# Splitting node features once into a DRAM table of high and low parts, and gathering both parts straight into the matmul operand

A Trainium2 kernel in raw Bass, reviewed for correctness before it was run.

## The reference

~~~python
import numpy as np
import jax
import jax.numpy as jnp
def _softmax(x, axis=-1):
    return jax.nn.softmax(x, axis=axis)
def _gelu(x):
    return jax.nn.gelu(x, approximate=True)
def _silu(x):
    return jax.nn.silu(x)
def _sigmoid(x):
    return jax.nn.sigmoid(x)
def _layernorm(x, axis=-1, eps=1e-05):
    m = jnp.mean(x, axis=axis, keepdims=True)
    v = jnp.var(x, axis=axis, keepdims=True)
    return (x - m) / jnp.sqrt(v + eps)
def _scatter_add(tgt, idx, src, axis=0):
    return tgt.at[idx].add(src)
def _segment_sum(src, seg, n):
    return jax.ops.segment_sum(src, seg, n)
kernel_name = 'mk_gnn_resnorm_d1_gnn_r8_1375a5'
def setup_inputs(seed: int=0):
    np.random.seed(seed)
    _w = jnp.asarray
    def _rec_inputs():
        import jax
        import jax.numpy as jnp
        _gk = jax.random.key(seed)
        x = -0.000202 + 1 * jax.random.normal(jax.random.fold_in(_gk, 1), (6250, 128), jnp.float32)
        _s = jax.random.randint(jax.random.fold_in(_gk, 2), (50000,), 0, 6250, jnp.int32)
        _d = jax.random.randint(jax.random.fold_in(_gk, 3), (50000,), 0, 6250, jnp.int32)
        _loop = jnp.arange(6250, dtype=jnp.int32)
        src = jnp.concatenate([_s, _d, _loop])
        dst = jnp.concatenate([_d, _s, _loop])
        _o = jnp.argsort(dst, stable=True)
        src = src[_o]
        dst = dst[_o]
        edge_type_40 = jax.random.randint(jax.random.fold_in(_gk, 13), (106250,), 0, 40, jnp.int32)
        return (x, src, dst, edge_type_40)
    x, src, dst, edge_type_40 = _rec_inputs()
    def _L0_gnn_setup():
        import jax, jax.numpy as jnp
        import numpy as np
        N, E, D, R = (6250, 200000, 128, 40)
        DIFFUSION_STEPS = 1
        key = jax.random.key(seed)
        ks = jax.random.split(key, 8)
        return {'h': jax.random.normal(ks[0], (N, D), dtype=jnp.float32), 'rFeatures': jax.random.normal(ks[1], (R, D), dtype=jnp.float32), 'relation_weights': jax.random.normal(ks[2], (R, D, D), dtype=jnp.float32) * (1.0 / np.sqrt(D)), 'loop_weight': jax.random.normal(ks[3], (D, D), dtype=jnp.float32) * (1.0 / np.sqrt(D)), 'norm': jax.random.uniform(ks[4], (N, 1), dtype=jnp.float32), 'edge_src': jax.random.randint(ks[5], (E,), 0, N, dtype=jnp.int32), 'edge_dst': jax.random.randint(ks[6], (E,), 0, N, dtype=jnp.int32), 'edge_type': jax.random.randint(ks[7], (E,), 0, R, dtype=jnp.int32)}
    _L0_gnn_all = _L0_gnn_setup()
    _L0_gnn_in = {k: v for k, v in _L0_gnn_all.items() if k in ('rFeatures', 'relation_weights', 'loop_weight')}
    del _L0_gnn_all
    return {'x': x, 'src': src, 'dst': dst, 'edge_type_40': edge_type_40, 'L0_gnn_rFeatures': _L0_gnn_in['rFeatures'], 'L0_gnn_relation_weights': _L0_gnn_in['relation_weights'], 'L0_gnn_loop_weight': _L0_gnn_in['loop_weight']}
def reference(x, src, dst, edge_type_40, L0_gnn_rFeatures, L0_gnn_relation_weights, L0_gnn_loop_weight):
    import jax
    import jax.numpy as jnp
    def _L0_gnn_ref(h, rFeatures, relation_weights, loop_weight, norm, edge_src, edge_dst, edge_type):
        import jax, jax.numpy as jnp
        import numpy as np
        N, E, D, R = (6250, 200000, 128, 40)
        DIFFUSION_STEPS = 1
        n, d = h.shape
        r = relation_weights.shape[0]
        seg = edge_dst.astype(jnp.int32) * r + edge_type.astype(jnp.int32)
        for _ in range(DIFFUSION_STEPS):
            S = jax.ops.segment_sum(h[edge_src], seg, num_segments=n * r).reshape(n, r, d)
            cnt = jax.ops.segment_sum(jnp.ones(edge_src.shape, h.dtype), seg, num_segments=n * r).reshape(n, r)
            agg = jnp.einsum('nrd,rdf->nf', S, relation_weights) + cnt @ rFeatures
            h = agg * norm
        h = jax.nn.relu(h + h @ loop_weight)
        return h
    deg = jnp.maximum(jax.ops.segment_sum(jnp.ones(dst.shape, jnp.float32), dst, num_segments=6250), 1.0)
    deg_isqrt = deg ** (-0.5)
    x = _layernorm(x + _L0_gnn_ref(x, L0_gnn_rFeatures, L0_gnn_relation_weights, L0_gnn_loop_weight, deg_isqrt[:, None], src, dst, edge_type_40), axis=-1)
    return x
_drawn_inputs = setup_inputs
def setup_inputs(seed=0):
    import zlib
    import numpy as np
    out = dict(_drawn_inputs(seed))
    spreads = {}
    factors = {}
    for name, (base, spread) in spreads.items():
        noise = np.random.default_rng([zlib.crc32(name.encode()), seed]).standard_normal(out[name].shape)
        drawn = base * np.exp(spread * noise) if base else spread * noise
        out[name] = jnp.asarray(drawn.astype(out[name].dtype))
    for name, factor in factors.items():
        out[name] = (out[name] * factor).astype(out[name].dtype)
    return out
~~~

## The kernel before

This version passed the check below.

Parts that the change does not touch are left out, as marked.

~~~python
from contextlib import ExitStack
import concourse.bass as bass
from concourse import mybir
ALU = mybir.AluOpType
AX = mybir.AxisListType
F32 = mybir.dt.float32
BF16 = mybir.dt.bfloat16
FP16 = mybir.dt.float16
I32 = mybir.dt.int32
F32R = mybir.dt.float32r
P = 128
N, E, D, R = 6250, 106250, 128, 40
EPS = 1e-05
BANK = 512
BLOCK = P
BLOCKS = -(-N // BLOCK)
LAST_ROWS = N - (BLOCKS - 1) * BLOCK
TPB = 17
TILES = BLOCKS * TPB
FULL = E // P
REST = E - FULL * P
assert TILES * P >= E
WIN = 12
COLS = R + 1
SEGS = 4
SEG = BLOCK + WIN
AHEAD = 5
COLS_T = TILES + TPB
POS = 20
POS_LOAD = 4
ROUND_SHIFT = 10
ROUND_MULT = -(-(1 << ROUND_SHIFT) // SEGS)
assert all(b * ROUND_MULT >> ROUND_SHIFT == b // SEGS for b in range(BLOCKS + 1))
HOTS = 9
HALF = 8
HALVES = [range(0, HALF), range(HALF, TPB)]
BANKS = 6
REUSE = 5
assert AHEAD >= REUSE
PAIR = 2
assert HALF % PAIR == 0
SAFE = 10
SUMS_FROM = 13
SUMS_LATE = 12
LAST_LATE = 8
LAST_SUMS_FROM = 11
LAST_SHARE = 3
FIN_LAST_AT = 10
FIN_AT, DEG_AT = 8, 16
LN_STEPS = 9
W_LOAD = 5
W_LOADS = R // W_LOAD + 1
CHECKS = 7
CLEARS = range(0, 1), range(1, 2)
USED = -(-E // P)
RAW = 2 * TPB
GROUPS = -(-TPB // 2)
LAST = BLOCKS - 1
FREE_W = 25
G_NODES = 448
G_CHUNKS = BLOCKS * BLOCK // G_NODES
G_RELS = 4
G_GROUPS = R // G_RELS
G_SETUP = 2
G_STEPS = 3 + R + 3 * G_CHUNKS
assert G_CHUNKS * G_NODES == BLOCKS * BLOCK and G_GROUPS * G_RELS == R
PARTS = 2
assert USED > LAST * TPB + SUMS_FROM and R % W_LOAD == 0 and FREE_W % W_LOAD == 0
def bank_of(k):
    return k % BANKS
assert all(bank_of(k) != bank_of(n % TPB) for k in range(TPB) for n in range(k + 1, k + REUSE))
def hot_of(k):
    return HOTS - 1 if k == TPB - 1 else k % (HOTS - 1)
def build(nc, x, src_main, src_rest, dst_main, dst_rest, type_main, type_rest, r_features, relation_w, loop_w, out):
    with ExitStack() as ctx:
        def sb(name, shape, dt):
            return ctx.enter_context(nc.sbuf_tensor(name, shape, dt))
        def psum(name, shape, dt=F32):
            return ctx.enter_context(nc.psum_tensor(name, shape, dt))
        def sem(name):
            return ctx.enter_context(nc.semaphore(name))
        w = sb("w", [P, COLS, D], F32)
        loop = sb("loop", [P, D], F32)
        ident = sb("ident", [P, P], F32)
        ones = sb("ones", [P, P], F32)
        src = sb("src", [P, COLS_T], I32)
        dst_f = sb("dst_f", [P, COLS_T], F32)
        typ_f = sb("typ_f", [P, COLS_T], F32)
        rel_f = sb("rel_f", [P, COLS_T], F32)
        key_f = sb("key_f", [P, COLS_T], F32)
        pos = sb("pos", [1, BLOCKS * POS], I32)
        iota = sb("iota", [P, R * WIN], FP16)
        ring = sb("ring", [P, COLS, SEGS * SEG], F32)
        def pieces(flat):
            at = 0
            while True:
                cols = yield (flat[:, at - cols:at] if at else None)
                at += cols
                assert at <= flat.shape[1]
        def pieces_in(flat):
            made = pieces(flat)
            next(made)
            return made.send
        piece = pieces_in(w[:, 0:FREE_W, :].rearrange("p r d -> p (r d)"))
        dst, typ = (piece(COLS_T).bitcast(I32) for _ in range(2))
        head, head_next, head_seg, head_off, head_gap, blk_i, rounds, pos_2d = (
            piece(POS)[0:BLOCKS].bitcast(I32) for _ in range(8))
        after = piece(TILES)
        iota_i = piece(R * WIN).bitcast(I32)
# ... lines 110 to 112 left out
        broken_sum = sb("broken_sum", [1, 1], F32)
        general = sb("general", [1, 4], I32)
        piece = pieces_in(ring[:].rearrange("p r n -> p (r n)"))
        g_agg, g_cnt = piece(BLOCKS * BLOCK), piece(BLOCKS * BLOCK)
        g_rows, g_rows_t, g_msg, g_type = (piece(P) for _ in range(4))
        g_hot, g_mask, g_from = piece(G_NODES), piece(R), piece(G_CHUNKS)
        g_src = sb("g_src", [P, 1], I32)
        raw = sb("raw", [P, RAW, D], F32)
        rows = sb("rows", [P, TPB, PARTS, D], F32R)
        hot = sb("hot", [P, HOTS, R * WIN], F32R)
        hot_node = sb("hot_node", [P, TPB, WIN], BF16)
        hot_type = sb("hot_type", [P, TPB, P], BF16)
        cnt_last = sb("cnt_last", [P, LAST_ROWS], F32)
        agg_sb = sb("agg_sb", [P, BLOCK], F32)
        cnt_sb = sb("cnt_sb", [P, BLOCK], F32)
        deg = sb("deg", [P, 1], F32)
        deg_root = sb("deg_root", [P, 1], F32)
        var_eps = sb("var_eps", [P, 1], F32)
        var_root = sb("var_root", [P, 1], F32)
        norm = sb("norm", [P, 1], F32)
        h_sb = sb("h_sb", [P, D], F32)
        x_blk = sb("x_blk", [P, D], F32)
        y_sb = sb("y_sb", [P, D], F32)
        y_sum = sb("y_sum", [P, 1], F32)
        y_mid = sb("y_mid", [P, D], F32)
        y_sq = sb("y_sq", [P, D], F32)
        rstd = sb("rstd", [P, 1], F32)
        out_sb = sb("out_sb", [P, D], F32)
        banks = [psum(f"win_ps{b}", [P, BANK]) for b in range(BANKS)]
        win_ps = [b[:, 0:COLS * WIN].rearrange("p (r n) -> p r n", n=WIN) for b in banks]
        agg_ps = psum("agg_ps", [P, BLOCK])
        fin_ps = psum("fin_ps", [P, D + 1])
        last_agg_ps = banks[3][:, 0:LAST_ROWS]
        last_fin_ps = banks[4][:, 0:D + 1]
        g_prod_ps = banks[5]
# ... lines 148 to 154 left out
        heads_loaded = sem("heads_loaded")
        w_loaded = sem("w_loaded")
        loop_loaded = sem("loop_loaded")
        loop_done = sem("loop_done")
        padded = sem("padded")
        iota_done = sem("iota_done")
        const_done = sem("const_done")
        zeros_done = sem("zeros_done")
        types_padded = sem("types_padded")
        high_done = sem("high_done")
        low_done = sem("low_done")
        meta = sem("meta")
        lo_spread = sem("lo_spread")
        pos_done = sem("pos_done")
        pos_ready = sem("pos_ready")
        ring_zero = sem("ring_zero")
        broken_done = sem("broken_done")
        broken_summed = sem("broken_summed")
        path_known = sem("path_known")
# ... lines 174 to 179 left out
        g_parts = sem("g_parts")
        gathered = [sem(f"gathered{k}") for k in range(TPB)]
        types_ready = sem("types_ready")
        hot_ready = sem("hot_ready")
        tile_done = sem("tile_done")
        copied = sem("copied")
        added = sem("added")
# ... lines 187 to 195 left out
        last_counted = sem("last_counted")
        def at_least(eng, s, v):
            if not isinstance(v, int) or v > 0:
                eng.wait_ge(s, v)
        def known(i, low):
            return not isinstance(i, int) or i >= low
        def known_less(i, high):
            return not isinstance(i, int) or i < high
        def seg_start(eng, block):
            if isinstance(block, int):
                return block % SEGS * SEG
            return eng.snap((block % SEGS) * SEG, min_val=0, max_val=(SEGS - 1) * SEG)
        def clear_ring(copy, segs):
            for s in segs:
                copy(ring[:, :, s * SEG:s * SEG + WIN], zeros[:])
                ins = copy(ring[:, :, s * SEG + BLOCK:(s + 1) * SEG], zeros[:])
            ins.then_inc(ring_zero, 1)
        def tiles_of(i):
            return min(TPB, USED - i * TPB) if isinstance(i, int) else TPB
        def group_of(t):
            return t // TPB * GROUPS + t % TPB // 2
        def pair_ahead(i, k):
            j = k // 2 + 1
            return (i, j) if j < GROUPS else (i + 1, 0)
        def pair_rows(i, j):
            n = min(2 * j + 2, tiles_of(i)) - 2 * j
            at = slice(2 * j, 2 * j + n)
            if isinstance(i, int):
                start = i % 2 * TPB + 2 * j
                return at, raw[:, start:start + n]
            start = (i % 2) * TPB + 2 * j
            return at, raw[:, bass.ds(start, n)]
        def window(eng, regs, i, k):
            if k % POS_LOAD == 0:
                n = min(POS_LOAD, TPB - k)
                at = i * POS + k
                eng.load(regs[k:k + n], pos[0:1, at:at + n] if isinstance(i, int) else pos[0:1, bass.ds(at, n)])
            return eng.snap(regs[k], min_val=0, max_val=SEGS * SEG - WIN)
        def path(eng, in_order, in_general):
            eng.wait_ge(path_known, 1)
            which = eng.alloc_register(f"path_{eng.engine.name}")
            eng.load(which, general[0:1, 0:1])
            with eng.If_eq(which, 0):
                in_order()
            with eng.Else():
                in_general()
        def g_tiles(tile):
            def loop_on(eng):
                tile(0)
                with eng.Fori(1, TILES) as t:
                    tile(t)
            return loop_on
        def column(t):
            return slice(t, t + 1) if isinstance(t, int) else bass.ds(t, 1)
        def nodes(c):
            return slice(c * BLOCK, (c + 1) * BLOCK) if isinstance(c, int) else bass.ds(c * BLOCK, BLOCK)
        def g_finish(eng, step):
            step(3, False, False, False, True)
            with eng.Fori(4, BLOCKS + 1) as i:
                step(i, False, False, False, True)
            for i in range(BLOCKS + 1, BLOCKS + 3):
                step(i, False, False, False, True)
        block = ctx.enter_context(nc.Block())
        @block.sync
        def _(sp):
            sp.dma_start(src[:, 0:TPB], src_main[:, 0:TPB]).then_inc(first_src_loaded, 16)
            for t, main in ((dst, dst_main), (typ, type_main)):
                sp.dma_start(t[:, 0:FULL], main).then_inc(edges_loaded, 16)
            sp.wait_ge(padded, 1)
            for t, rest in ((dst, dst_rest), (typ, type_rest)):
                sp.dma_start(t[0:REST, FULL:FULL + 1], rest).then_inc(edges_loaded, 16)
            sp.dma_start(src[:, TPB:FULL], src_main[:, TPB:FULL]).then_inc(src_loaded, 16)
            sp.dma_start(src[0:REST, FULL:FULL + 1], src_rest).then_inc(src_loaded, 16)
            sp.dma_start(loop[:], loop_w).then_inc(loop_loaded, 16)
            sp.dma_start(x_blk[:], x[0:P, :]).then_inc(x_blk_loaded, 16)
            sp.wait_ge(const_done, 1)
            sp.dma_start(w[0:R, R, :], r_features).then_inc(w_loaded, 16)
            sp.wait_ge(pos_done, 1)
            sp.dma_start(pos[:].rearrange("o (b k) -> o b k", k=POS)[:, :, 0:TPB], pos_2d[:, 0:TPB]).then_inc(pos_ready, 16)
            w_v = relation_w.rearrange("r d f -> d r f")
            for r in range(FREE_W, R, W_LOAD):
                sp.dma_start(w[:, r:r + W_LOAD, :], w_v[:, r:r + W_LOAD]).then_inc(w_loaded, 16)
            sp.wait_ge(pos_ready, 16)
            for r in range(0, FREE_W, W_LOAD):
                sp.dma_start(w[:, r:r + W_LOAD, :], w_v[:, r:r + W_LOAD]).then_inc(w_loaded, 16)
            sp.wait_ge(src_loaded, 2 * 16)
            def in_order():
                pass
            def g_load(t):
                if not isinstance(t, int):
                    sp.wait_ge(g_step, t * G_STEPS + G_SETUP)
                sp.dma_start(g_src[:], src[:, column(t)]).then_inc(g_idx, 16)
            path(sp, in_order, lambda: g_tiles(g_load)(sp))
        @block.gpsimd
        def _(pool):
            nc.gpsimd.memset(src[:, FULL:], 0)
            nc.gpsimd.memset(typ[:, FULL:], 0)
            nc.gpsimd.memset(dst[:, FULL:], N).then_inc(padded, 1)
# ... lines 294 to 298 left out
            nc.gpsimd.iota(iota_i, pattern=[[1, R * WIN]], base=0, channel_multiplier=0)
            nc.gpsimd.iota(blk_i, pattern=[[0, POS]], base=0, channel_multiplier=1).then_inc(iota_done, 1)
            pool.wait_ge(const_done, 1)
            nc.gpsimd.affine_select(out=ident[:], in_=ident[:], compare_op=ALU.not_equal, fill=1.0, base=0,
                                    pattern=[[-1, P]], channel_multiplier=1).then_inc(const_done, 1)
            def gather(t):
                i, k = divmod(t, TPB)
                if i:
                    pool.wait_ge(gathered[k], i * 16)
                if t >= RAW:
                    pool.wait_ge(low_done, group_of(t - RAW) + 1)
                n = min(P, E - t * P)
                pool.indirect_dma_start(
                    raw[0:n, t % RAW], None, x, bass.IndirectOffsetOnAxis(ap=src[0:n, t:t + 1], axis=0)).then_inc(
                        gathered[k], 16)
            pool.wait_ge(first_src_loaded, 16)
            for t in range(TPB):
                gather(t)
            def in_order():
                pool.wait_ge(src_loaded, 2 * 16)
                for t in range(TPB, USED):
                    gather(t)
            def g_gather():
                pool.indirect_dma_start(g_rows, None, x, bass.IndirectOffsetOnAxis(ap=g_src[:], axis=0)).then_inc(
                    g_gathered, 16)
            def in_general():
                for k in range(TPB):
                    pool.wait_ge(gathered[k], 16)
                pool.wait_ge(g_step, G_SETUP)
                pool.wait_ge(g_idx, 16)
                g_gather()
                want, then = (pool.alloc_register(f"g_want{n}") for n in range(2))
                pool.reg_mov(then, 2 * 16)
                with pool.Fori(1, TILES):
                    pool.reg_mov(want, then)
                    pool.wait_ge(g_idx, want)
                    pool.reg_add(then, want, 16)
                    g_gather()
            path(pool, in_order, in_general)
        @block.scalar
        def _(act):
            act.wait_ge(padded, 2)
            for t, skip in ((head, 0), (head_next, 1)):
                whole_blocks, more = divmod(FULL - skip, TPB)
                act.dma_start(t[0:whole_blocks, 0:TPB], dst_main[0, skip:skip + whole_blocks * TPB].rearrange(
                    "(b k) -> b k", k=TPB)).then_inc(heads_loaded, 16)
                act.dma_start(t[whole_blocks:whole_blocks + 1, 0:more], dst_main[
                    0:1, skip + whole_blocks * TPB:FULL]).then_inc(heads_loaded, 16)
                act.dma_start(t[whole_blocks:whole_blocks + 1, more:more + 1], dst_rest[0:1, :]).then_inc(heads_loaded, 16)
            act.wait_ge(zeros_done, 1)
            clear_ring(nc.scalar.copy, CLEARS[1])
            def high(i, j):
                at, whole = pair_rows(i, j)
                for k in range(at.start, at.stop):
                    act.wait_ge(gathered[k], (i + 1) * 16)
                nc.scalar.copy(rows[:, at, 0], whole).then_inc(high_done, 1)
            regs = [act.alloc_register(f"act_pos{k}") for k in range(TPB)]
            def step(i, tiles, sums, late, fin):
                if tiles and isinstance(i, int):
                    act.wait_ge(pos_ready, 16)
                for k in range(TPB):
                    if tiles and k < tiles_of(i):
                        t = i * TPB + k
                        if k % 2 == 0:
                            ahead, j = pair_ahead(i, k)
                            if known_less(ahead, BLOCKS) and 2 * j < tiles_of(ahead):
                                high(ahead, j)
                        if k == 0:
                            if isinstance(i, int) and i == 0:
                                act.wait_ge(ring_zero, len(CLEARS))
                            if known(i, 1):
                                act.wait_ge(cleared, i)
                        start = window(act, regs, i, k)
                        act.wait_ge(tile_done, t + 1)
                        at_least(act, copied, t)
                        nc.scalar.copy(ring[:, :, bass.ds(start + 1, WIN - 1)],
                                       win_ps[bank_of(k)][:, :, 1:WIN]).then_inc(copied, 1)
                    if late and k == 8:
                        c = i - 2
                        if known(i, 3):
                            act.wait_ge(merged, i - 2)
                        at_least(act, fin_done, c)
                        if not tiles or not known(i, 3):
                            act.wait_ge(copied, min(i * TPB, USED))
                            act.wait_ge(added, min(i * TPB, USED))
                        s = seg_start(act, c)
                        nc.scalar.copy(cnt_sb[:], ring[:, R, bass.ds(s, BLOCK)] if not isinstance(s, int) else
                                       ring[:, R, s:s + BLOCK]).then_inc(agg_ready, 1)
                    if late and k == (SUMS_LATE - 1 if known_less(i, LAST) else LAST_LATE):
                        act.wait_ge(sums_done, i - 1)
                        nc.scalar.copy(agg_sb[:], agg_ps[:]).then_inc(agg_ready, 1)
                    if fin:
                        c = i - 3
# ... lines 392 to 406 left out
            def g_turn(t):
                act.wait_ge(g_turned, t + 1)
                nc.scalar.copy(g_rows_t, g_turn_ps).then_inc(g_copied, 1)
            def g_finish_step(i, tiles, sums, late, fin):
                c = i - 3
                act.wait_ge(g_step, G_SETUP + TILES * G_STEPS)
                at_least(act, fin_done, c)
                nc.scalar.copy(cnt_sb[:], g_cnt[:, nodes(c)]).then_inc(agg_ready, 1)
                act.wait_ge(sums_done, c + 1)
                nc.scalar.copy(agg_sb[:], agg_ps[:]).then_inc(agg_ready, 1)
                step(i, tiles, sums, late, fin)
            def in_general():
# ... lines 419 to 433 left out
            def drain():
                s = seg_start(act, LAST - 1)
                act.wait_ge(merged, LAST - 1)
                act.wait_ge(fin_done, LAST - 1)
                nc.scalar.copy(cnt_sb[:], ring[:, R, s:s + BLOCK]).then_inc(agg_ready, 1)
                root_of_degree(LAST - 2)
                act.wait_ge(merged, LAST)
                s = seg_start(act, LAST)
                nc.scalar.copy(cnt_last[:], ring[:, R, s:s + LAST_ROWS]).then_inc(agg_ready, 1)
                next_x(LAST - 2)
                root_and_store(LAST - 2)
                act.wait_ge(sums_done, LAST)
                nc.scalar.copy(agg_sb[:], agg_ps[:]).then_inc(agg_ready, 1)
                root_of_degree(LAST - 1)
                next_x(LAST - 1)
                root_and_store(LAST - 1)
                root_of_degree(LAST)
                act.wait_ge(sums_done, LAST + 1)
                nc.scalar.copy(agg_sb[:, 0:LAST_ROWS], last_agg_ps).then_inc(agg_ready, 1)
                root_and_store(LAST)
            def in_order():
                high(0, 0)
                run(act, step)
                drain()
            path(act, in_order, in_general)
            act.wait_ge(stored, BLOCKS * 16)
        @block.vector
        def _(dve):
            done = [0]
            def chain(ins):
                done[0] += 1
# ... lines 465 to 496 left out
            nc.vector.tensor_copy(worst[0:1, 3:4], head[0:1, 0:1])
            chain(nc.vector.tensor_tensor(rounds[:, tiles], head_seg[:, tiles], blk_i[:, tiles], ALU.subtract))
            nc.vector.tensor_reduce(worst[0:BLOCKS, 4:5], rounds[:, tiles], AX.X, ALU.max)
            nc.vector.tensor_reduce(worst[0:BLOCKS, 5:6], rounds[:, tiles], AX.X, ALU.min)
            chain(nc.vector.tensor_reduce(worst[0:BLOCKS, 6:7], rounds[:, SAFE:TPB], AX.X, ALU.min))
            for n, (op, limit) in enumerate(((ALU.is_lt, 0), (ALU.is_gt, 0), (ALU.is_gt, WIN - 1), (ALU.is_gt, WIN - 1),
                                             (ALU.is_gt, 1), (ALU.is_lt, -1), (ALU.is_lt, 0))):
                ins = nc.vector.tensor_scalar(broken[:, n:n + 1], worst[:, n:n + 1], float(limit), None, op)
            ins.then_inc(broken_done, 1)
            dve.wait_ge(broken_summed, 1)
            chain(nc.vector.reduce_sum(broken_sum[:], broken_ps, AX.X))
            nc.vector.tensor_copy(general[0:1, 0:1], broken_sum[:]).then_inc(path_known, 1)
            nc.vector.scalar_tensor_tensor(out=head_off[:, tiles], in0=head_seg[:, tiles], scalar=float(SEG),
                                           in1=head_off[:, tiles], op0=ALU.mult, op1=ALU.add)
            chain(nc.vector.tensor_scalar(rounds[:, tiles], head_seg[:, tiles], float(ROUND_MULT), None, ALU.mult))
            chain(nc.vector.tensor_scalar(rounds[:, tiles], rounds[:, tiles], ROUND_SHIFT, None, ALU.arith_shift_right))
            nc.vector.scalar_tensor_tensor(out=pos_2d[:, tiles], in0=rounds[:, tiles], scalar=-float(SEGS * SEG),
                                           in1=head_off[:, tiles], op0=ALU.mult, op1=ALU.add).then_inc(pos_done, 1)
            dve.wait_ge(const_done, 2)
            dve.wait_ge(loop_loaded, 16)
            nc.vector.tensor_tensor(loop[:], loop[:], ident[:], ALU.add).then_inc(loop_done, 1)
            regs = [dve.alloc_register(f"dve_pos{k}") for k in range(TPB)]
            def low(i, j):
                at, whole = pair_rows(i, j)
                dve.wait_ge(high_done, i * GROUPS + j + 1)
                nc.vector.tensor_tensor(rows[:, at, 1], whole, rows[:, at, 0].bitcast(F32), ALU.subtract).then_inc(low_done, 1)
            def one_hot(t, buffer):
                nc.vector.tensor_scalar(hot[:, buffer], iota[:], key_f[:, column(t)], None, ALU.is_equal).then_inc(
                    hot_ready, 1)
            def one_hot_types(i, h):
                ks, t = HALVES[h], i * TPB + HALVES[h][0]
                n = len(ks)
                ts = slice(t, t + n) if isinstance(t, int) else bass.ds(t, n)
                at = slice(ks[0], ks[0] + n)
                nc.vector.tensor_tensor(
# ... lines 532 to 536 left out
            def finish(c, k, ps=fin_ps, n=P):
                if k == 3:
                    if ps is fin_ps:
                        dve.wait_ge(fin_done, c + 1)
                    else:
                        dve.wait_ge(last_counted, 1)
                    nc.vector.tensor_scalar(deg[0:n], ps[0:n, D:D + 1], 1.0, None, ALU.max).then_inc(ln, 1)
                if k == 6:
                    dve.wait_ge(rooted, 2 * c + 1)
                    nc.vector.reciprocal(norm[:], deg_root[:]).then_inc(ln, 1)
                if k == 7:
                    dve.wait_ge(ln, c * LN_STEPS + 2)
                    if ps is not fin_ps:
                        dve.wait_ge(fin_done, c + 1)
                    nc.vector.tensor_scalar(h_sb[0:n], ps[0:n, 0:D], norm[0:n], 0.0, ALU.mult, ALU.max).then_inc(ln, 1)
                if k == 8:
                    dve.wait_ge(ln, c * LN_STEPS + 3)
                    dve.wait_ge(x_blk_loaded, (c + 1) * 16)
                    nc.vector.tensor_tensor(y_sb[:], h_sb[:], x_blk[:], ALU.add).then_inc(ln, 1)
                if k == 9:
                    dve.wait_ge(ln, c * LN_STEPS + 4)
                    nc.vector.reduce_sum(y_sum[:], y_sb[:], AX.X).then_inc(ln, 1)
                if k == 10:
                    dve.wait_ge(ln, c * LN_STEPS + 5)
                    nc.vector.tensor_scalar(y_mid[:], y_sb[:], float(D), y_sum[:], ALU.mult, ALU.subtract).then_inc(ln, 1)
                if k == 11:
                    dve.wait_ge(ln, c * LN_STEPS + 6)
                    nc.vector.tensor_tensor_reduce(out=y_sq[:], in0=y_mid[:], in1=y_mid[:], scale=1.0 / D ** 3, scalar=EPS,
                                                   op0=ALU.mult, op1=ALU.add, accum_out=var_eps[:]).then_inc(ln, 1)
                if k == 13:
                    dve.wait_ge(rooted, 2 * c + 2)
                    nc.vector.reciprocal(rstd[:], var_root[:]).then_inc(ln, 1)
                if k == 14:
                    dve.wait_ge(ln, c * LN_STEPS + 8)
                    at_least(dve, stored, c * 16)
                    nc.vector.tensor_scalar(out_sb[:], y_mid[:], rstd[:], 1.0 / D, ALU.mult, ALU.mult).then_inc(ln, 1)
            def merge(i, tiles):
                dve.wait_ge(added, i * TPB + SAFE if tiles else USED)
                if not tiles:
                    dve.wait_ge(copied, USED)
                head, tail = seg_start(dve, i - 1), seg_start(dve, i - 2)
                nc.vector.tensor_tensor(
                    ring[:, :, bass.ds(head, WIN)], ring[:, :, bass.ds(head, WIN)],
                    ring[:, :, bass.ds(tail + BLOCK, WIN)], ALU.add).then_inc(merged, 1)
            def clear(i):
                if known(i, 2):
# ... lines 583 to 585 left out
                old = seg_start(dve, i - 2)
                nc.vector.tensor_copy(ring[:, :, bass.ds(old, WIN)], zeros[:])
                nc.vector.tensor_copy(ring[:, :, bass.ds(old + BLOCK, WIN)], zeros[:]).then_inc(cleared, 1)
            def step(i, tiles, sums, late, fin):
                c = i - 3
                for k in range(TPB):
                    if sums and known(i, 2) and k == SAFE:
                        merge(i, tiles)
                    if tiles and k < tiles_of(i):
                        t = i * TPB + k
                        if k % 2 == 0:
                            ahead, j = pair_ahead(i, k)
                            if known_less(ahead, BLOCKS) and 2 * j < tiles_of(ahead):
                                low(ahead, j)
                        if k == 4:
                            one_hot_types(i, 1)
                        if k == 14 and known_less(i, LAST):
                            clear(i)
                        if k == 13 and known_less(i, LAST):
                            one_hot_types(i + 1, 0)
                        if known_less(t + AHEAD, USED):
                            one_hot(t + AHEAD, hot_of((k + AHEAD) % TPB))
                        start = window(dve, regs, i, k)
                        dve.wait_ge(copied, t + 1)
                        at_least(dve, added, t)
                        if k == 0 and known(i, 1):
                            dve.wait_ge(cleared, i)
                        a = ring[:, :, bass.ds(start, 1)]
                        nc.vector.tensor_tensor(a, a, win_ps[bank_of(k)][:, :, 0:1], ALU.add).then_inc(added, 1)
                    if fin:
                        finish(c, k)
            def drain():
                merge(LAST + 1, False)
                for c in range(LAST - 2, LAST):
                    for k in range(TPB):
                        finish(c, k)
                for k in range(TPB):
                    finish(LAST, k, last_fin_ps, LAST_ROWS)
            def in_order():
                one_hot_types(0, 0)
                for t in range(AHEAD):
                    one_hot(t, hot_of(t))
                low(0, 0)
                dve.wait_ge(pos_ready, 16)
                dve.wait_ge(ring_zero, len(CLEARS))
                run(dve, step)
                drain()
            def g_tile(t):
                n = [t * G_STEPS + G_SETUP]
                def then(ins):
                    n[0] = n[0] + 1
                    ins.then_inc(g_step, 1)
                    dve.wait_ge(g_step, n[0])
                then(nc.vector.tensor_scalar(g_mask, iota[:, 0:R], typ_f[:, column(t)], None, ALU.is_equal))
                then(nc.vector.tensor_scalar(g_type, iota[:, 0:P], typ_f[:, column(t)], None, ALU.is_equal))
                then(nc.vector.tensor_scalar(g_from, iota[:, 0:G_CHUNKS], -float(G_NODES), dst_f[:, column(t)], ALU.mult,
                                             ALU.add))
                for r in range(R):
# ... lines 644 to 646 left out
                    if r == 0:
                        then(nc.vector.tensor_scalar(g_msg, product, g_mask[:, 0:1], None, ALU.mult))
                    else:
                        then(nc.vector.scalar_tensor_tensor(out=g_msg, in0=product, scalar=g_mask[:, r:r + 1], in1=g_msg,
                                                            op0=ALU.mult, op1=ALU.add))
# ... lines 652 to 657 left out
            def in_general():
                dve.wait_ge(pos_ready, 16)
                dve.wait_ge(ring_zero, len(CLEARS))
                nc.vector.memset(g_agg, 0.0).then_inc(g_step, 1)
                nc.vector.memset(g_cnt, 0.0).then_inc(g_step, 1)
# ... lines 663 to 667 left out
        def _(pe):
# ... lines 669 to 678 left out
            def tile(i, k):
                t = i * TPB + k
                if k % PAIR == 0:
                    if k in (0, HALF):
                        pe.wait_ge(types_ready, 2 * i + 1 + k // HALF)
                    pair = range(k, min(k + PAIR, tiles_of(i)))
                    last = i * TPB + pair[-1]
                    if known(last, REUSE):
                        pe.wait_ge(added, last - REUSE + 1)
                    else:
                        pe.wait_ge(hot_ready, last + 1)
                    for n in pair:
                        nc.tensor.matmul(banks[bank_of(n)][:, R * WIN:COLS * WIN], hot_type[:, n], hot_node[:, n],
                                         start=True, stop=True)
                if k % 2 == 0:
                    pe.wait_ge(low_done, i * GROUPS + k // 2 + 1)
                for part in range(PARTS):
                    ins = nc.tensor.matmul(banks[bank_of(k)][:, 0:R * WIN], rows[:, k, part, :], hot[:, hot_of(k)],
                                           start=False, stop=(part == PARTS - 1), skip_group_check=True)
                ins.then_inc(tile_done, 1)
            slots = TPB - SUMS_FROM + SUMS_LATE
            late_from = COLS * (TPB - SUMS_FROM) // slots
            def relations(rs, seg):
                for r in rs:
                    ins = nc.tensor.matmul(agg_ps[:], w[:, r, :], ring[:, r, bass.ds(seg, BLOCK)], start=(r == 0),
                                           stop=(r == COLS - 1))
                if COLS - 1 in rs:
                    ins.then_inc(sums_done, 1)
            def slot(n):
                return range(COLS * n // slots, COLS * (n + 1) // slots)
            def late_slot(n):
                left = COLS - late_from
                return range(late_from + left * n // LAST_LATE, late_from + left * (n + 1) // LAST_LATE)
            def finish_sums(c):
                pe.wait_ge(agg_ready, 2 * (c + 1))
# ... lines 714 to 790 left out
            def in_general():
                pe.wait_ge(w_loaded, W_LOADS * 16)
                g_tiles(g_tile)(pe)
                g_finish(pe, g_finish_step)
            def in_order():
                run(pe, step)
                drain()
            path(pe, in_order, in_general)
def run(eng, step):
    for i in range(4):
        step(i, True, i >= 1, i >= 2, i >= 3)
    with eng.Fori(4, LAST) as i:
        step(i, True, True, True, True)
    step(LAST, True, True, True, True)
_OUT = (N, D)
def kernel(x, src, dst, edge_type_40, L0_gnn_rFeatures, L0_gnn_relation_weights, L0_gnn_loop_weight):
    import numpy as np
    import concourse.bacc as bacc
    from concourse.bass_utils import run_bass_kernel_spmd
    nc = bacc.Bacc("TRN2", target_bir_lowering=False, num_devices=1)
    arrays = {"x": np.ascontiguousarray(x)}
    for name, a in (("src", src), ("dst", dst), ("type", edge_type_40)):
        a = np.asarray(a)
        arrays[f"{name}_main"] = np.ascontiguousarray(a[:FULL * P].reshape(FULL, P).T)
# ... lines 815 to 818 left out
    args = [nc.dram_tensor(k, a.shape, mybir.dt.from_np(a.dtype), kind="ExternalInput").ap() for k, a in arrays.items()]
    out = nc.dram_tensor("out", _OUT, F32, kind="ExternalOutput").ap()
# ... lines 821 to 824 left out
~~~

## The change

Each edge tile used to gather raw feature rows, which ScalarE rounded to the high part and VectorE subtracted to form the low part. The new version splits every node row once, in ten stages during blocks 0 and 1, and stores both halves in the internal DRAM tensor `x_parts`. From block 5 on, GpSimd gathers 256-wide rows of it directly into `rows`, so the per-tile split leaves the steady loop. The first five blocks keep the old path, with the split running further ahead, and `y_sq` is dropped in favour of `h_sb` to save space.

~~~diff
--- before.py
+++ after.py
@@ -54,26 +54,39 @@
 CLEARS = range(0, 1), range(1, 2)
 USED = -(-E // P)
 RAW = 2 * TPB
 GROUPS = -(-TPB // 2)
+HIGH_AHEAD = 4
+LOW_AHEAD = 3
 LAST = BLOCKS - 1
 FREE_W = 25
+PLAIN_BLOCKS = 5
+PLAIN = PLAIN_BLOCKS * TPB
+X_PARTS = 125
+X_ROWS = N // X_PARTS
+STAGE = 5
+STAGES = X_ROWS // STAGE
+assert X_PARTS * STAGE * STAGES == N
+STAGE_AT = {0: (2, 5, 8, 11, 14), 1: (2, 5, 8, 11)}
+STAGED_FIRST = 1
 G_NODES = 448
 G_CHUNKS = BLOCKS * BLOCK // G_NODES
 G_RELS = 4
 G_GROUPS = R // G_RELS
 G_SETUP = 2
 G_STEPS = 3 + R + 3 * G_CHUNKS
 assert G_CHUNKS * G_NODES == BLOCKS * BLOCK and G_GROUPS * G_RELS == R
 PARTS = 2
+assert STAGED_FIRST + sum(len(v) for v in STAGE_AT.values()) == STAGES and PLAIN_BLOCKS >= 4
 assert USED > LAST * TPB + SUMS_FROM and R % W_LOAD == 0 and FREE_W % W_LOAD == 0
 def bank_of(k):
     return k % BANKS
 assert all(bank_of(k) != bank_of(n % TPB) for k in range(TPB) for n in range(k + 1, k + REUSE))
 def hot_of(k):
     return HOTS - 1 if k == TPB - 1 else k % (HOTS - 1)
 def build(nc, x, src_main, src_rest, dst_main, dst_rest, type_main, type_rest, r_features, relation_w, loop_w, out):
     with ExitStack() as ctx:
+        x_parts = nc.dram_tensor("x_parts", [N, PARTS * D], F32, kind="Internal").ap()
         def sb(name, shape, dt):
             return ctx.enter_context(nc.sbuf_tensor(name, shape, dt))
         def psum(name, shape, dt=F32):
             return ctx.enter_context(nc.psum_tensor(name, shape, dt))
@@ -118,8 +131,10 @@
         g_hot, g_mask, g_from = piece(G_NODES), piece(R), piece(G_CHUNKS)
         g_src = sb("g_src", [P, 1], I32)
         raw = sb("raw", [P, RAW, D], F32)
         rows = sb("rows", [P, TPB, PARTS, D], F32R)
+        x_in = sb("x_in", [X_PARTS, STAGE, D], F32)
+        x_out = sb("x_out", [X_PARTS, 2, STAGE, PARTS, D], F32R)
         hot = sb("hot", [P, HOTS, R * WIN], F32R)
         hot_node = sb("hot_node", [P, TPB, WIN], BF16)
         hot_type = sb("hot_type", [P, TPB, P], BF16)
         cnt_last = sb("cnt_last", [P, LAST_ROWS], F32)
@@ -134,9 +149,8 @@
         x_blk = sb("x_blk", [P, D], F32)
         y_sb = sb("y_sb", [P, D], F32)
         y_sum = sb("y_sum", [P, 1], F32)
         y_mid = sb("y_mid", [P, D], F32)
-        y_sq = sb("y_sq", [P, D], F32)
         rstd = sb("rstd", [P, 1], F32)
         out_sb = sb("out_sb", [P, D], F32)
         banks = [psum(f"win_ps{b}", [P, BANK]) for b in range(BANKS)]
         win_ps = [b[:, 0:COLS * WIN].rearrange("p (r n) -> p r n", n=WIN) for b in banks]
@@ -160,8 +174,12 @@
         iota_done = sem("iota_done")
         const_done = sem("const_done")
         zeros_done = sem("zeros_done")
         types_padded = sem("types_padded")
+        stage_loaded = sem("stage_loaded")
+        stage_high = sem("stage_high")
+        stage_low = sem("stage_low")
+        staged = sem("staged")
         high_done = sem("high_done")
         low_done = sem("low_done")
         meta = sem("meta")
         lo_spread = sem("lo_spread")
@@ -213,11 +231,13 @@
         def tiles_of(i):
             return min(TPB, USED - i * TPB) if isinstance(i, int) else TPB
         def group_of(t):
             return t // TPB * GROUPS + t % TPB // 2
-        def pair_ahead(i, k):
-            j = k // 2 + 1
-            return (i, j) if j < GROUPS else (i + 1, 0)
+        def pair_ahead(i, k, by):
+            j = k // 2 + by
+            return (i, j) if j < GROUPS else (i + 1, j - GROUPS)
+        def stage_of(i, k):
+            return STAGED_FIRST + sum(len(STAGE_AT[b]) for b in range(i)) + STAGE_AT[i].index(k)
         def pair_rows(i, j):
             n = min(2 * j + 2, tiles_of(i)) - 2 * j
             at = slice(2 * j, 2 * j + n)
             if isinstance(i, int):
@@ -265,8 +285,13 @@
             for t, rest in ((dst, dst_rest), (typ, type_rest)):
                 sp.dma_start(t[0:REST, FULL:FULL + 1], rest).then_inc(edges_loaded, 16)
             sp.dma_start(src[:, TPB:FULL], src_main[:, TPB:FULL]).then_inc(src_loaded, 16)
             sp.dma_start(src[0:REST, FULL:FULL + 1], src_rest).then_inc(src_loaded, 16)
+            x_v = x.rearrange("(p n) d -> p n d", n=X_ROWS)
+            parts_v = x_parts.rearrange("(p n) (c d) -> p n c d", n=X_ROWS, d=D)
+            def stage_load(n):
+                sp.dma_start(x_in[:], x_v[:, n * STAGE:(n + 1) * STAGE]).then_inc(stage_loaded, 16)
+            stage_load(0)
             sp.dma_start(loop[:], loop_w).then_inc(loop_loaded, 16)
             sp.dma_start(x_blk[:], x[0:P, :]).then_inc(x_blk_loaded, 16)
             sp.wait_ge(const_done, 1)
             sp.dma_start(w[0:R, R, :], r_features).then_inc(w_loaded, 16)
@@ -279,9 +304,13 @@
             for r in range(0, FREE_W, W_LOAD):
                 sp.dma_start(w[:, r:r + W_LOAD, :], w_v[:, r:r + W_LOAD]).then_inc(w_loaded, 16)
             sp.wait_ge(src_loaded, 2 * 16)
             def in_order():
-                pass
+                for n in range(STAGES):
+                    sp.wait_ge(stage_low, n + 1)
+                    if n + 1 < STAGES:
+                        stage_load(n + 1)
+                    sp.dma_start(parts_v[:, n * STAGE:(n + 1) * STAGE], x_out[:, n % 2].bitcast(F32)).then_inc(staged, 16)
             def g_load(t):
                 if not isinstance(t, int):
                     sp.wait_ge(g_step, t * G_STEPS + G_SETUP)
                 sp.dma_start(g_src[:], src[:, column(t)]).then_inc(g_idx, 16)
@@ -304,14 +333,21 @@
             def gather(t):
                 i, k = divmod(t, TPB)
                 if i:
                     pool.wait_ge(gathered[k], i * 16)
+                n = min(P, E - t * P)
+                if t >= PLAIN:
+                    if t == PLAIN:
+                        pool.wait_ge(staged, STAGES * 16)
+                    pool.wait_ge(tile_done, t - TPB + 1)
+                    pool.indirect_dma_start(
+                        rows[0:n, k].rearrange("p c d -> p (c d)").bitcast(F32), None, x_parts,
+                        bass.IndirectOffsetOnAxis(ap=src[0:n, t:t + 1], axis=0)).then_inc(gathered[k], 16)
+                    return
                 if t >= RAW:
                     pool.wait_ge(low_done, group_of(t - RAW) + 1)
-                n = min(P, E - t * P)
                 pool.indirect_dma_start(
-                    raw[0:n, t % RAW], None, x, bass.IndirectOffsetOnAxis(ap=src[0:n, t:t + 1], axis=0)).then_inc(
-                        gathered[k], 16)
+                    raw[:, t % RAW], None, x, bass.IndirectOffsetOnAxis(ap=src[:, t:t + 1], axis=0)).then_inc(gathered[k], 16)
             pool.wait_ge(first_src_loaded, 16)
             for t in range(TPB):
                 gather(t)
             def in_order():
@@ -346,8 +382,13 @@
                     0:1, skip + whole_blocks * TPB:FULL]).then_inc(heads_loaded, 16)
                 act.dma_start(t[whole_blocks:whole_blocks + 1, more:more + 1], dst_rest[0:1, :]).then_inc(heads_loaded, 16)
             act.wait_ge(zeros_done, 1)
             clear_ring(nc.scalar.copy, CLEARS[1])
+            def stage_high_part(n):
+                act.wait_ge(stage_loaded, (n + 1) * 16)
+                if n >= 2:
+                    act.wait_ge(staged, (n - 1) * 16)
+                nc.scalar.copy(x_out[:, n % 2, :, 0], x_in[:]).then_inc(stage_high, 1)
             def high(i, j):
                 at, whole = pair_rows(i, j)
                 for k in range(at.start, at.stop):
                     act.wait_ge(gathered[k], (i + 1) * 16)
@@ -359,16 +400,18 @@
                 for k in range(TPB):
                     if tiles and k < tiles_of(i):
                         t = i * TPB + k
                         if k % 2 == 0:
-                            ahead, j = pair_ahead(i, k)
-                            if known_less(ahead, BLOCKS) and 2 * j < tiles_of(ahead):
+                            ahead, j = pair_ahead(i, k, HIGH_AHEAD)
+                            if isinstance(ahead, int) and ahead < PLAIN_BLOCKS:
                                 high(ahead, j)
                         if k == 0:
                             if isinstance(i, int) and i == 0:
                                 act.wait_ge(ring_zero, len(CLEARS))
                             if known(i, 1):
                                 act.wait_ge(cleared, i)
+                        if isinstance(i, int) and k in STAGE_AT.get(i, ()):
+                            stage_high_part(stage_of(i, k))
                         start = window(act, regs, i, k)
                         act.wait_ge(tile_done, t + 1)
                         at_least(act, copied, t)
                         nc.scalar.copy(ring[:, :, bass.ds(start + 1, WIN - 1)],
@@ -451,9 +494,12 @@
                 act.wait_ge(sums_done, LAST + 1)
                 nc.scalar.copy(agg_sb[:, 0:LAST_ROWS], last_agg_ps).then_inc(agg_ready, 1)
                 root_and_store(LAST)
             def in_order():
-                high(0, 0)
+                for n in range(STAGED_FIRST):
+                    stage_high_part(n)
+                for j in range(HIGH_AHEAD):
+                    high(0, j)
                 run(act, step)
                 drain()
             path(act, in_order, in_general)
             act.wait_ge(stored, BLOCKS * 16)
@@ -515,8 +561,12 @@
             dve.wait_ge(const_done, 2)
             dve.wait_ge(loop_loaded, 16)
             nc.vector.tensor_tensor(loop[:], loop[:], ident[:], ALU.add).then_inc(loop_done, 1)
             regs = [dve.alloc_register(f"dve_pos{k}") for k in range(TPB)]
+            def stage_low_part(n):
+                dve.wait_ge(stage_high, n + 1)
+                nc.vector.tensor_tensor(x_out[:, n % 2, :, 1], x_in[:], x_out[:, n % 2, :, 0].bitcast(F32),
+                                        ALU.subtract).then_inc(stage_low, 1)
             def low(i, j):
                 at, whole = pair_rows(i, j)
                 dve.wait_ge(high_done, i * GROUPS + j + 1)
                 nc.vector.tensor_tensor(rows[:, at, 1], whole, rows[:, at, 0].bitcast(F32), ALU.subtract).then_inc(low_done, 1)
@@ -560,9 +610,9 @@
                     dve.wait_ge(ln, c * LN_STEPS + 5)
                     nc.vector.tensor_scalar(y_mid[:], y_sb[:], float(D), y_sum[:], ALU.mult, ALU.subtract).then_inc(ln, 1)
                 if k == 11:
                     dve.wait_ge(ln, c * LN_STEPS + 6)
-                    nc.vector.tensor_tensor_reduce(out=y_sq[:], in0=y_mid[:], in1=y_mid[:], scale=1.0 / D ** 3, scalar=EPS,
+                    nc.vector.tensor_tensor_reduce(out=h_sb[:], in0=y_mid[:], in1=y_mid[:], scale=1.0 / D ** 3, scalar=EPS,
                                                    op0=ALU.mult, op1=ALU.add, accum_out=var_eps[:]).then_inc(ln, 1)
                 if k == 13:
                     dve.wait_ge(rooted, 2 * c + 2)
                     nc.vector.reciprocal(rstd[:], var_root[:]).then_inc(ln, 1)
@@ -593,10 +643,10 @@
                         merge(i, tiles)
                     if tiles and k < tiles_of(i):
                         t = i * TPB + k
                         if k % 2 == 0:
-                            ahead, j = pair_ahead(i, k)
-                            if known_less(ahead, BLOCKS) and 2 * j < tiles_of(ahead):
+                            ahead, j = pair_ahead(i, k, LOW_AHEAD)
+                            if isinstance(ahead, int) and ahead < PLAIN_BLOCKS:
                                 low(ahead, j)
                         if k == 4:
                             one_hot_types(i, 1)
                         if k == 14 and known_less(i, LAST):
@@ -604,8 +654,10 @@
                         if k == 13 and known_less(i, LAST):
                             one_hot_types(i + 1, 0)
                         if known_less(t + AHEAD, USED):
                             one_hot(t + AHEAD, hot_of((k + AHEAD) % TPB))
+                        if isinstance(i, int) and k in STAGE_AT.get(i, ()):
+                            stage_low_part(stage_of(i, k))
                         start = window(dve, regs, i, k)
                         dve.wait_ge(copied, t + 1)
                         at_least(dve, added, t)
                         if k == 0 and known(i, 1):
@@ -624,9 +676,12 @@
             def in_order():
                 one_hot_types(0, 0)
                 for t in range(AHEAD):
                     one_hot(t, hot_of(t))
-                low(0, 0)
+                for n in range(STAGED_FIRST):
+                    stage_low_part(n)
+                for j in range(LOW_AHEAD):
+                    low(0, j)
                 dve.wait_ge(pos_ready, 16)
                 dve.wait_ge(ring_zero, len(CLEARS))
                 run(dve, step)
                 drain()
@@ -689,9 +744,11 @@
                         pe.wait_ge(hot_ready, last + 1)
                     for n in pair:
                         nc.tensor.matmul(banks[bank_of(n)][:, R * WIN:COLS * WIN], hot_type[:, n], hot_node[:, n],
                                          start=True, stop=True)
-                if k % 2 == 0:
+                if not known_less(i, PLAIN_BLOCKS) or not isinstance(i, int):
+                    pe.wait_ge(gathered[k], (i + 1) * 16)
+                elif k % 2 == 0:
                     pe.wait_ge(low_done, i * GROUPS + k // 2 + 1)
                 for part in range(PARTS):
                     ins = nc.tensor.matmul(banks[bank_of(k)][:, 0:R * WIN], rows[:, k, part, :], hot[:, hot_of(k)],
                                            start=False, stop=(part == PARTS - 1), skip_group_check=True)
@@ -796,11 +853,11 @@
                 run(pe, step)
                 drain()
             path(pe, in_order, in_general)
 def run(eng, step):
-    for i in range(4):
+    for i in range(PLAIN_BLOCKS):
         step(i, True, i >= 1, i >= 2, i >= 3)
-    with eng.Fori(4, LAST) as i:
+    with eng.Fori(PLAIN_BLOCKS, LAST) as i:
         step(i, True, True, True, True)
     step(LAST, True, True, True, True)
 _OUT = (N, D)
 def kernel(x, src, dst, edge_type_40, L0_gnn_rFeatures, L0_gnn_relation_weights, L0_gnn_loop_weight):
~~~

## The check

The check is the build for the chip, then a run in the instruction-level simulator with its race detector on. The run must end, and the outputs must be finite and agree with the reference within bounds. The ways it can end:

A. it passes
B. a data race: two accesses to the same memory (SBUF, PSUM or DRAM) that nothing orders, a PSUM bank conflict among them
C. a semaphore race: a wait that different increments can meet, or an increment or clear that is not ordered with a wait and can change what the wait sees
D. deadlock or hang: instructions wait on each other for ever, whether the build finds the cycle, the simulator stops, or the run times out
E. NaN or inf turns up in an output or on the way
F. wrong values: finite, but they differ from the reference by more than the check allows
G. a read of memory that was never written or still holds another tile's data, or an access out of bounds
H. the build refuses the kernel: no space, an operand or instruction that the hardware rules do not allow, or a check of the builder such as low-precision accumulation
I. the chip stops the program with an error

## The review, before the run

**Steady gather into `rows`.** GpSimd writes slot `k` after `pool.wait_ge(tile_done, t - TPB + 1)`, so the matmul that last read the slot is over. PE reads after `pe.wait_ge(gathered[k], (i + 1) * 16)`. Only one gather per `gathered[k]` is in flight, because of `pool.wait_ge(gathered[k], i * 16)`. Safe.

**Handover at tile 85.** All of `x_parts` is covered by `staged >= 160`, the total of ten DMAs, so this wait is unambiguous. Rows: 125 × 5 × 10 = 6250, with the same `(p n)` mapping on load and store. No unwritten row is gathered.

**Last tile.** It has n = 10. Partitions 10 to 127 of slot 14 keep finite rows from block 47, under the same padded one-hots as before. Safe.

**Lookahead.** High: `high(0, 0..3)`, then k = 0..8 gives j = 4..8, and k = 10..16 gives the next block's 0..3. Low covers 0..2, then 3..8, then the next 0..2. Every pair occurs once and in order, so `i * GROUPS + j + 1` holds. Next-block slots are k−10 and k−9 for high and k−12 and k−11 for low. Those tiles are already finished when written.

**Removed `low_done` wait in the loop.** `added >= last - 4` implies add `last - 5`, and `one_hot(last)` precedes that add on VectorE. The `hot` buffer stays ordered.

**`x_in`.** `stage_load(n+1)` follows `stage_low >= n+1`, and low follows high, so both readers are done. `stage_loaded` never has two loads in flight.

**`h_sb` as scratch.** Step 11 waits for `ln` 6, past the step-8 read. The next block's step 7 waits for `(c+1)*9 + 2`, past step 11. Safe.

**Deadlock.** Part n needs load n, which needs low n−1, issued at an earlier tile. `staged` is fed by SP alone. No cycle found.

**Space.** The visible tensors sum to about 212,000 bytes, taking `zeros` as fp32, against about 208 KiB. This is tight; dropping `y_sq` helps it fit.

**Numerics.** The rounding and the subtraction are the same as before.

**Least trusted: `staged` as the guard for `x_out`.** ScalarE reuses buffer `n % 2` after `act.wait_ge(staged, (n - 1) * 16)`, which is meant to say that stores 0..n−2 have landed. SP issues stores after `sp.wait_ge(stage_low, n + 1)` only and never waits for the previous store.

Take n = 2. `stage_high_part(2)` needs load 2, issued in SP iteration 1. The next SP instruction is store 1, on the same semaphore. ScalarE then waits for `staged >= 16`, meaning store 0, but nothing orders the completion of store 0 before the increments of store 1. Part 1 waits on no store, since `n >= 2` is false. For later n, the wait at part n−1 covers stores up to n−3, so stores n−2 and n−1 can both be in flight.

The Trainium skill's "DMA: Bandwidth & Descriptors" says DMAs from one issuing engine do not complete in order, and that two in flight on one semaphore can jointly meet a wait meant for the first. Here 125 partitions give k = 5 engines, so each store posts 11 counts at once. Two stores make 22, which meets 16 before store 0 has landed. The count alone then does not tell ScalarE that store 0 has finished reading `x_out[:, 0]`.

Stages lie about three tiles apart, so the values probably come out right in a timed run. A detector that reasons from ordering should still object. The rest of the kernel avoids this pattern: `gathered[k]` has its own prior wait, and `first_src_loaded` is separate from `src_loaded`. The fix is one semaphore per `x_out` half, or an SP wait for the previous store.

Chances: A 31, B 6, C 51, D 2, E 1, F 1, G 1, H 6, I 1.

Forecast: C

## The result

The version failed with a semaphore race.

~~~text
SemaphoreRace: Activation (I-4396) waits for semaphore $115 staged >= 16, which can be met by SP (I-83) (incremented it to 16) and also by SP (I-86) (incremented it to 32): on hardware the wait may pass after either.
~~~

## The repair

A later version passed the same check. Against the failing version:

~~~diff
--- before.py
+++ after.py
@@ -172,19 +172,19 @@
         loop_done = sem("loop_done")
         padded = sem("padded")
         iota_done = sem("iota_done")
         const_done = sem("const_done")
         zeros_done = sem("zeros_done")
         types_padded = sem("types_padded")
         stage_loaded = sem("stage_loaded")
         stage_high = sem("stage_high")
         stage_low = sem("stage_low")
-        staged = sem("staged")
+        staged = [sem(f"staged{h}") for h in range(2)]
         high_done = sem("high_done")
         low_done = sem("low_done")
         meta = sem("meta")
         lo_spread = sem("lo_spread")
         pos_done = sem("pos_done")
         pos_ready = sem("pos_ready")
         ring_zero = sem("ring_zero")
         broken_done = sem("broken_done")
         broken_summed = sem("broken_summed")
@@ -303,19 +303,20 @@
             sp.wait_ge(pos_ready, 16)
             for r in range(0, FREE_W, W_LOAD):
                 sp.dma_start(w[:, r:r + W_LOAD, :], w_v[:, r:r + W_LOAD]).then_inc(w_loaded, 16)
             sp.wait_ge(src_loaded, 2 * 16)
             def in_order():
                 for n in range(STAGES):
                     sp.wait_ge(stage_low, n + 1)
                     if n + 1 < STAGES:
                         stage_load(n + 1)
-                    sp.dma_start(parts_v[:, n * STAGE:(n + 1) * STAGE], x_out[:, n % 2].bitcast(F32)).then_inc(staged, 16)
+                    sp.dma_start(parts_v[:, n * STAGE:(n + 1) * STAGE], x_out[:, n % 2].bitcast(F32)).then_inc(
+                        staged[n % 2], 16)
             def g_load(t):
                 if not isinstance(t, int):
                     sp.wait_ge(g_step, t * G_STEPS + G_SETUP)
                 sp.dma_start(g_src[:], src[:, column(t)]).then_inc(g_idx, 16)
             path(sp, in_order, lambda: g_tiles(g_load)(sp))
         @block.gpsimd
         def _(pool):
             nc.gpsimd.memset(src[:, FULL:], 0)
             nc.gpsimd.memset(typ[:, FULL:], 0)
@@ -331,19 +332,20 @@
             nc.gpsimd.affine_select(out=ident[:], in_=ident[:], compare_op=ALU.not_equal, fill=1.0, base=0,
                                     pattern=[[-1, P]], channel_multiplier=1).then_inc(const_done, 1)
             def gather(t):
                 i, k = divmod(t, TPB)
                 if i:
                     pool.wait_ge(gathered[k], i * 16)
                 n = min(P, E - t * P)
                 if t >= PLAIN:
                     if t == PLAIN:
-                        pool.wait_ge(staged, STAGES * 16)
+                        for h in range(2):
+                            pool.wait_ge(staged[h], len(range(h, STAGES, 2)) * 16)
                     pool.wait_ge(tile_done, t - TPB + 1)
                     pool.indirect_dma_start(
                         rows[0:n, k].rearrange("p c d -> p (c d)").bitcast(F32), None, x_parts,
                         bass.IndirectOffsetOnAxis(ap=src[0:n, t:t + 1], axis=0)).then_inc(gathered[k], 16)
                     return
                 if t >= RAW:
                     pool.wait_ge(low_done, group_of(t - RAW) + 1)
                 pool.indirect_dma_start(
                     raw[:, t % RAW], None, x, bass.IndirectOffsetOnAxis(ap=src[:, t:t + 1], axis=0)).then_inc(gathered[k], 16)
@@ -380,19 +382,19 @@
                     "(b k) -> b k", k=TPB)).then_inc(heads_loaded, 16)
                 act.dma_start(t[whole_blocks:whole_blocks + 1, 0:more], dst_main[
                     0:1, skip + whole_blocks * TPB:FULL]).then_inc(heads_loaded, 16)
                 act.dma_start(t[whole_blocks:whole_blocks + 1, more:more + 1], dst_rest[0:1, :]).then_inc(heads_loaded, 16)
             act.wait_ge(zeros_done, 1)
             clear_ring(nc.scalar.copy, CLEARS[1])
             def stage_high_part(n):
                 act.wait_ge(stage_loaded, (n + 1) * 16)
                 if n >= 2:
-                    act.wait_ge(staged, (n - 1) * 16)
+                    act.wait_ge(staged[n % 2], n // 2 * 16)
                 nc.scalar.copy(x_out[:, n % 2, :, 0], x_in[:]).then_inc(stage_high, 1)
             def high(i, j):
                 at, whole = pair_rows(i, j)
                 for k in range(at.start, at.stop):
                     act.wait_ge(gathered[k], (i + 1) * 16)
                 nc.scalar.copy(rows[:, at, 0], whole).then_inc(high_done, 1)
             regs = [act.alloc_register(f"act_pos{k}") for k in range(TPB)]
             def step(i, tiles, sums, late, fin):
                 if tiles and isinstance(i, int):
~~~

## Why

The lines at fault are the one semaphore shared by all ten stores and the wait that reads it as a per-store count:

`sp.dma_start(parts_v[:, n * STAGE:(n + 1) * STAGE], x_out[:, n % 2].bitcast(F32)).then_inc(staged, 16)`

`act.wait_ge(staged, (n - 1) * 16)`

`x_out` has two halves. Before part n, ScalarE must know that store n−2, the last reader of half `n % 2`, has finished. It asks this by counting 16 per completed store.

The message names a wait for 16, and (n − 1) * 16 = 16 gives n = 2. With `STAGED_FIRST = 1` and `STAGE_AT[0]` starting 2, 5, part 1 sits at k = 2 and part 2 at k = 5 of block 0. The only other wait on `staged` is the gather's, for 160. The increments to 16 and to 32 are the first and second stores, n = 0 and n = 1.

The order of events is as follows.

1. SP passes `sp.wait_ge(stage_low, n + 1)` for n = 0, issues load 1, then store 0.
2. ScalarE makes part 1 with no wait on `staged`, because `if n >= 2:` is false. VectorE makes its low part, and `stage_low` reaches 2.
3. SP issues load 2 and store 1. It has never waited for store 0.
4. ScalarE reaches part 2, which needs load 2. SP issues store 1 directly after that load without having waited for store 0, so the increments of both stores can meet ScalarE's wait for `staged >= 16`.

Nothing orders the increments of store 0 before those of store 1. A value of 16 may therefore come from either store, or in pieces from both. That is what the tool says: "on hardware the wait may pass after either".

By the same reading, each later part n has a wait that the increments of both stores n−2 and n−1 can meet. The tool reports only the wait for 16, so the others are an inference from the code.

The repair makes `staged` a pair, one semaphore per half. Three lines carry the cure: `staged = [sem(f"staged{h}") for h in range(2)]`, the store's `staged[n % 2], 16`, and `act.wait_ge(staged[n % 2], n // 2 * 16)`. For n = 2 the wait is `staged[0] >= 16`, and only store 0 can supply it.

The next increment of `staged[0]` comes from store 2. SP issues that after `stage_low >= 3`, which follows `stage_high >= 3`, which follows part 2's own wait. So each semaphore has at most one store in flight. The counts hold to the end: n = 8 waits for 64 from stores 0, 2, 4, 6, and n = 9 waits for 64 from stores 1, 3, 5, 7. So each wait on `staged` can be met in one way only, which cures the fault that the tool reports.

The gather's change, `len(range(h, STAGES, 2)) * 16`, follows from the split: 80 on each half. The old wait for 160 was the full total of ten stores, could be met only once all had landed, and was not at fault.

The rest of the first change is untouched by the repair and passed in the later version: the gather into `rows`, the lookahead of 4 and 3, the shared `stage_loaded`, and `h_sb` as scratch. An SP wait for the previous store before issuing the next would be another candidate; not run.

The failing run does not show whether any value came out wrong, since only the race is reported.

## On a chip

By the Trainium skill's "DMA: Bandwidth & Descriptors", an HWDGE store whose slowest dimension is 125 uses 5 engines and posts 11 counts at once, so two stores in flight can reach 22 with no data landed. That count alone would not tell ScalarE that store 0 has finished reading half 0 of `x_out`. This rests on that page and the code; no chip run is shown, and the spacing of the stages may often hide it.

## The review in hindsight

The review named the fault and chose the right letter. The deciding step was to ask whether a second increment of `staged` could be in flight while ScalarE waited for the first: "SP issues stores after `sp.wait_ge(stage_low, n + 1)` only and never waits for the previous store." It then picked n = 2, noted that part 1 waits on no store, and saw that the load part 2 needs is issued just before store 1. These are the wait for 16 and the two increments that the tool reports.

It also rightly separated the harmless waits on shared counters from the faulty one. The gather's 160 is a full total, and `stage_loaded` never has two loads in flight; the repair leaves the latter as it was, and that version passed. The first of its two proposed fixes, one semaphore per half of `x_out`, is the one the repair uses. The second, an SP wait, was not run.

No step in it is contradicted by the runs.

## What to carry to other kernels

When a change adds a double-buffered DMA whose buffer is reused on a completion count, ask for every intermediate wait whether the next DMA on the same semaphore can already be in flight. If it can, and nothing made its issuer wait for the previous transfer, the count does not say which transfer landed, even when one engine issues them all in order. Give each buffer its own semaphore, and check that its next increment can be issued only after the wait on the previous one has passed. A wait for the full total of all DMAs that ever increment the semaphore does not have this problem.
